# Move the logit-pad memset from Pool to the Vector engine and tighten Pool ordering before the shared-expert low-part subtractions

A Trainium2 kernel in raw Bass, reviewed for correctness before it was run.

## The reference

~~~python
import numpy as np
import jax
import jax.numpy as jnp
def _softmax(x, axis=-1):
    return jax.nn.softmax(x, axis=axis)
def _gelu(x):
    return jax.nn.gelu(x, approximate=True)
def _silu(x):
    return jax.nn.silu(x)
def _sigmoid(x):
    return jax.nn.sigmoid(x)
def _layernorm(x, axis=-1, eps=1e-05):
    m = jnp.mean(x, axis=axis, keepdims=True)
    v = jnp.var(x, axis=axis, keepdims=True)
    return (x - m) / jnp.sqrt(v + eps)
def _scatter_add(tgt, idx, src, axis=0):
    return tgt.at[idx].add(src)
def _segment_sum(src, seg, n):
    return jax.ops.segment_sum(src, seg, n)
kernel_name = 'mk_pixart_resid_d1_seqx_r8_116e7c'
def setup_inputs(seed: int=0):
    np.random.seed(seed)
    _w = jnp.asarray
    def _rec_inputs():
        import jax
        import jax.numpy as jnp
        _rk = jax.random.key(seed)
        x = -0.0002928 + 1 * jax.random.normal(jax.random.fold_in(_rk, 1), (8, 128, 256), jnp.float32)
        _lenS = 128 - jax.random.randint(jax.random.fold_in(_rk, 7), (8,), 0, max(1, 128 // 4) + 1, jnp.int32)
        _lenS2 = 128 - jax.random.randint(jax.random.fold_in(_rk, 8), (8,), 0, max(1, 128 // 4) + 1, jnp.int32)
        _ctx_2048P = jax.random.normal(jax.random.fold_in(_rk, 11), (8, 16, 256), jnp.float32)
        _ctx_2048c = jax.random.dirichlet(jax.random.fold_in(_rk, 511), 0.3 * jnp.ones((16,), jnp.float32), (8, 128))
        _ctx_2048t = jnp.einsum('bsk,bkd->bsd', _ctx_2048c, _ctx_2048P)
        _ctx_2048t = _ctx_2048t * jax.lax.rsqrt(jnp.mean(jnp.square(_ctx_2048t)) + 1e-12) * 0.953939
        ctx_2048 = -1.39393e-06 + 0.999914 * (_ctx_2048t + 0.3 * jax.random.normal(jax.random.fold_in(_rk, 611), (8, 128, 256), jnp.float32))
        itok_B_779_1933 = jax.random.randint(jax.random.fold_in(_rk, 12), (8,), 779, 1934, jnp.int32)
        return (x, ctx_2048, itok_B_779_1933)
    x, ctx_2048, itok_B_779_1933 = _rec_inputs()
    def _L0_xcond_setup():
        import jax, jax.numpy as jnp
        import numpy as np
        NUM_HEADS = 8
        HEAD_DIM = 64
        AVG_K_LENGTH = 20
        SCALE = 1.0 / (HEAD_DIM ** 0.5 * float(np.log(AVG_K_LENGTH)))
        key = jax.random.key(seed)
        k1, k2, k3, k4 = jax.random.split(key, 4)
        B, HD, LQ, LK = (4, NUM_HEADS * HEAD_DIM, 256, 256)
        q = jax.random.normal(k1, (B, HD, LQ), dtype=jnp.float32)
        k = jax.random.normal(k2, (B, HD, LK), dtype=jnp.float32)
        v = jax.random.normal(k3, (B, HD, LK), dtype=jnp.float32)
        k_length = jax.random.randint(k4, (B,), 64, LK + 1, dtype=jnp.int32)
        return {'q': q, 'k': k, 'v': v, 'k_length': k_length}
    _L0_xcond_all = _L0_xcond_setup()
    _L0_xcond_in = {k: v for k, v in _L0_xcond_all.items() if k in ()}
    del _L0_xcond_all
    def _L0_ffn_setup():
        import jax, jax.numpy as jnp
        import numpy as np
        B, S, D = (4, 256, 256)
        E = 8
        H = 352
        CAP_F = 1.0
        def _moe(x, Wg, W1, W3, W2, sw1, sw3, sw2):
            b, sl, d = x.shape
            T = b * sl
            C = int(CAP_F * T / E)
            xt = x.reshape(T, d)
            probs = jax.nn.softmax(xt @ Wg, axis=-1)
            eidx = jnp.argmax(probs, axis=-1)
            gate = jnp.take_along_axis(probs, eidx[:, None], 1)[:, 0]
            oh = jax.nn.one_hot(eidx, E, dtype=jnp.int32)
            pos = (jnp.cumsum(oh, axis=0) * oh).sum(-1) - 1
            keep = pos < C
            flat = jnp.where(keep, eidx * C + pos, E * C)
            xd = jnp.zeros((E * C, d), x.dtype).at[flat].set(xt, mode='drop')
            xd = xd.reshape(E, C, d)
            h = jax.nn.silu(jnp.einsum('ecd,edh->ech', xd, W1)) * jnp.einsum('ecd,edh->ech', xd, W3)
            oe = jnp.einsum('ech,ehd->ecd', h, W2).reshape(E * C, d)
            out = jnp.take(oe, jnp.minimum(flat, E * C - 1), axis=0)
            out = out * (gate * keep.astype(x.dtype))[:, None]
            shared = jax.nn.silu(xt @ sw1) * (xt @ sw3) @ sw2
            return (out + shared).reshape(b, sl, d)
        key = jax.random.key(seed)
        ks = jax.random.split(key, 8)
        s = lambda fan: 1.0 / np.sqrt(fan)
        return {'x': jax.random.normal(ks[0], (B, S, D), jnp.float32), 'Wg': jax.random.normal(ks[1], (D, E), jnp.float32) * s(D), 'W1': jax.random.normal(ks[2], (E, D, H), jnp.float32) * s(D), 'W3': jax.random.normal(ks[3], (E, D, H), jnp.float32) * s(D), 'W2': jax.random.normal(ks[4], (E, H, D), jnp.float32) * s(H), 'sw1': jax.random.normal(ks[5], (D, H), jnp.float32) * s(D), 'sw3': jax.random.normal(ks[6], (D, H), jnp.float32) * s(D), 'sw2': jax.random.normal(ks[7], (H, D), jnp.float32) * s(H)}
    _L0_ffn_all = _L0_ffn_setup()
    _L0_ffn_in = {k: v for k, v in _L0_ffn_all.items() if k in ('Wg', 'W1', 'W3', 'W2', 'sw1', 'sw3', 'sw2')}
    del _L0_ffn_all
    return {'x': x, 'ctx_2048': ctx_2048, 'itok_B_779_1933': itok_B_779_1933, 'L0_ffn_Wg': _L0_ffn_in['Wg'], 'L0_ffn_W1': _L0_ffn_in['W1'], 'L0_ffn_W3': _L0_ffn_in['W3'], 'L0_ffn_W2': _L0_ffn_in['W2'], 'L0_ffn_sw1': _L0_ffn_in['sw1'], 'L0_ffn_sw3': _L0_ffn_in['sw3'], 'L0_ffn_sw2': _L0_ffn_in['sw2']}
def reference(x, ctx_2048, itok_B_779_1933, L0_ffn_Wg, L0_ffn_W1, L0_ffn_W3, L0_ffn_W2, L0_ffn_sw1, L0_ffn_sw3, L0_ffn_sw2):
    import jax
    import jax.numpy as jnp
    def _L0_xcond_ref(q, k, v, k_length):
        import jax, jax.numpy as jnp
        import numpy as np
        NUM_HEADS = 8
        HEAD_DIM = 64
        AVG_K_LENGTH = 20
        SCALE = 1.0 / (HEAD_DIM ** 0.5 * float(np.log(AVG_K_LENGTH)))
        b, hd, lq = q.shape
        lk = k.shape[-1]
        d = hd // NUM_HEADS
        qh = q.reshape(b, NUM_HEADS, d, lq)
        kh = k.reshape(b, NUM_HEADS, d, lk)
        vh = v.reshape(b, NUM_HEADS, d, lk)
        s = SCALE * jnp.log(k_length.astype(jnp.float32))[:, None, None, None]
        attn = jnp.einsum('bhdq,bhdk->bhqk', qh, kh)
        attn = jax.nn.softmax(s * attn, axis=-1)
        out = jnp.einsum('bhqk,bhdk->bhdq', attn, vh)
        return out.reshape(b, hd, lq)
    def _L0_ffn_ref(x, Wg, W1, W3, W2, sw1, sw3, sw2):
        import jax, jax.numpy as jnp
        import numpy as np
        B, S, D = (4, 256, 256)
        E = 8
        H = 352
        CAP_F = 1.0
        def _moe(x, Wg, W1, W3, W2, sw1, sw3, sw2):
            b, sl, d = x.shape
            T = b * sl
            C = int(CAP_F * T / E)
            xt = x.reshape(T, d)
            probs = jax.nn.softmax(xt @ Wg, axis=-1)
            eidx = jnp.argmax(probs, axis=-1)
            gate = jnp.take_along_axis(probs, eidx[:, None], 1)[:, 0]
            oh = jax.nn.one_hot(eidx, E, dtype=jnp.int32)
            pos = (jnp.cumsum(oh, axis=0) * oh).sum(-1) - 1
            keep = pos < C
            flat = jnp.where(keep, eidx * C + pos, E * C)
            xd = jnp.zeros((E * C, d), x.dtype).at[flat].set(xt, mode='drop')
            xd = xd.reshape(E, C, d)
            h = jax.nn.silu(jnp.einsum('ecd,edh->ech', xd, W1)) * jnp.einsum('ecd,edh->ech', xd, W3)
            oe = jnp.einsum('ech,ehd->ecd', h, W2).reshape(E * C, d)
            out = jnp.take(oe, jnp.minimum(flat, E * C - 1), axis=0)
            out = out * (gate * keep.astype(x.dtype))[:, None]
            shared = jax.nn.silu(xt @ sw1) * (xt @ sw3) @ sw2
            return (out + shared).reshape(b, sl, d)
        return _moe(x, Wg, W1, W3, W2, sw1, sw3, sw2)
    x = x + _L0_xcond_ref(_layernorm(x, axis=-1), ctx_2048, ctx_2048, itok_B_779_1933)
    x = x + _L0_ffn_ref(_layernorm(x, axis=-1), L0_ffn_Wg, L0_ffn_W1, L0_ffn_W3, L0_ffn_W2, L0_ffn_sw1, L0_ffn_sw3, L0_ffn_sw2)
    return x
_drawn_inputs = setup_inputs
def setup_inputs(seed=0):
    import zlib
    import numpy as np
    out = dict(_drawn_inputs(seed))
    spreads = {}
    factors = {}
    for name, (base, spread) in spreads.items():
        noise = np.random.default_rng([zlib.crc32(name.encode()), seed]).standard_normal(out[name].shape)
        drawn = base * np.exp(spread * noise) if base else spread * noise
        out[name] = jnp.asarray(drawn.astype(out[name].dtype))
    for name, factor in factors.items():
        out[name] = (out[name] * factor).astype(out[name].dtype)
    return out
~~~

## The kernel before

This version failed with a data race:

~~~text
RaceCondition: Serialization hazard (Pool instruction with Q7 core 6 writing SBUF partitions 96-111 then Pool instruction with Q7 core 0 writing SBUF partitions 96-111): the earlier instruction is Pool instruction #61 and engine Pool is only synchronized with Pool instructions through #60 when the current instruction issues; two Q7 cores both reading, or both writing, the same 16 SBUF partitions at the same time can corrupt data and hang the Pool engine (seen on trn2 hardware). Make the Pool engine wait for the earlier instruction's completion before it issues the current one.
Earlier instruction:
I-264 :  PL TensorScalarPtr wait:S[x_shift]>=6 out=[dt.float32@rk_set+1290:[[2064, 128], [1, 256]]] in=[dt.float32@xs_set+1280:[[2048, 128], [1, 256]], dt.float32@rstd2_set+5:[[8, 128], [1, 1]], dt.float32@mrs2_set+5:[[8, 128], [1, 1]]] op0=AluOpType.mult reverse0=False op1=AluOpType.add reverse1=False apply_transpose=False is_tensor_scalar_addr=False is_scalar_tensor_tensor=False is_tensor_tensor_scan=False negate_second_output=False  update:S[x2_made]++1
Current instruction:
I-268 :  PL Memset wait:S[k_made]>=12 out=[dt.float32@late_set+198144:[[2048, 32], [1, 512]]] mode=Const constant=0  update:S[lgt_set]++1
~~~

Parts that the change does not touch are left out, as marked.

~~~python
from contextlib import ExitStack
import concourse.bass as bass
import numpy as np
from concourse import mybir
F32 = mybir.dt.float32
F32R = mybir.dt.float32r
BF16 = mybir.dt.bfloat16
I32 = mybir.dt.int32
U32 = mybir.dt.uint32
ALU = mybir.AluOpType
ACT = mybir.ActivationFunctionType
AX_X = mybir.AxisListType.X
P = 128
B, D = 8, 256
H, HD = 8, 16
NH = B * H
NG = NH // 4
E, C, F = 8, 128, 352
DC = D // P
FC = 3
FL = F - 2 * P
SCALE = 1.0 / (64 ** 0.5 * float(np.log(20)))
EPS = 1e-5
HEADS = (0, 2, 5, 7, 1, 3, 4, 6)
ROWS = 32
NS = 3
NPT = 3
LAG = 7
FIRST = 12
UNREAD_FIRST = 13
UNREAD = {0: 4, 2: 4, 4: 4, 6: 3, 7: 2, 8: 2, 9: 2}
TURNS = NH // 2
CHUNKS = ((0, 1), (1, 2), (2, 4), (4, 6), (6, B))
EAGER = 2
LATE = {2: 3, 3: 7, 4: 14}
IDENT, TRI, ECOL, NUMBER = 0, P, 2 * P, 2 * P + B * E
OWN, SHIFT = NUMBER + B, NUMBER + B + 2
CONST_COLS = SHIFT + 2
WG = E
S1, S3, S2 = 0, DC * (F + WG), DC * (F + WG) + DC * F
SCOLS = S2 + FC * D
W1, W3, W2 = 0, DC * F, 2 * DC * F
WCOLS = W2 + FC * D
UP_HALVES = ((W1, W3), (W3, W2))
NW = 5
DW = D + 2
NO_TOKEN = 4 * B * P
LOADS = ((0, 1), (1, 2), (2, 4), (4, E))
END = TURNS + LAG
def turns(offset, *last):
    return [4 * b + offset for b in range(B - len(last))] + [END + n for n in last]
WEIGH = [(2 * m + LAG + 3, 2 * m + LAG + 4) for m in range(NG - 1)] + [(END, END)]
OUT_COPY, OUT_TURN, OUT_SCALE = turns(LAG + 6, 3), turns(LAG + 7, 4), turns(LAG + 7, 5)
OUT_BACK, OUT_ADD, STATS = turns(LAG + 8, 6), turns(LAG + 8, 7), turns(LAG + 8, 7)
TRSTD, TNORM = turns(LAG + 9, 8), turns(LAG + 9, 9)
TTURN, THI, TLOW = turns(LAG + 10, 10), turns(LAG + 10, 11), turns(LAG + 10, 12)
TAIL = END + 3
SHARED_SPLIT = 14
SHARED_PIECES = [(n * SCOLS // 6, (n + 1) * SCOLS // 6) for n in range(6)]
VALUES = [2 * n for n in range(B // 2)]
MROW = [4 * b + 4 for b in range(B)]
X_USERS = sorted((t, kind, b) for kind, of in (("maxima", MROW), ("output", OUT_TURN), ("back", OUT_BACK),
                                               ("tokens", TTURN)) for b, t in enumerate(of))
ROUTE = ("lmax", "ldif", "cand", "first", "oh", "cum", "pos", "past", "slot", "idx", "rec", "lsum", "ltwo",
         "gate")
ROUTED = ((0, 4), (4, B))
HALF = B // 2
UPS = ((0, 2), (0, 0), (0, 1), (1, 2), (1, 0), (1, 1))
ROWS_OF = (P, P, FL)
def routed(part, step):
    return part * len(ROUTE) + ROUTE.index(step) + 1
def constants():
# ... lines 73 to 76 left out
    c[:, ECOL:NUMBER] = np.tile(E - np.arange(E), B)[None, :]
    c[:, NUMBER:OWN] = P * np.arange(B)[None, :] + r[:, None]
    for half in range(2):
        c[:, OWN + half] = r // HD % 2 == half
        c[:, SHIFT + half] = r % ROWS == HD * (1 - half)
    return c
def block_kernel(nc, x, ctx_in, lens, wg, w1, w3, w2, sw1, sw3, sw2, consts, out):
    with ExitStack() as es:
        def sb(name, shape, dt):
            return es.enter_context(nc.sbuf_tensor(name, shape, dt))
        def sem(name):
            return es.enter_context(nc.semaphore(name))
        xd_dram = nc.dram_tensor("expert_rows", [E * C, DW], F32, kind="Internal").ap()
# ... lines 90 to 141 left out
        with ExitStack() as attention:
            def attend(name, shape):
                return attention.enter_context(nc.sbuf_tensor(name, shape, F32))
# ... lines 145 to 149 left out
        late = sb("late", [P, 4, 4 * P], F32)
        sig, lgt = [late[:, i] for i in range(3)], late[:, 3]
        hThi = sb("hThi", [P, 2, FC, 4 * P], F32R)
        hTlo = sb("hTlo", [P, 2, FC, 4 * P], F32R)
# ... lines 154 to 165 left out
        bank = [es.enter_context(nc.psum_tensor(f"bank{i}", [P, 512], F32)) for i in range(8)]
# ... lines 167 to 187 left out
        cst_copied, len_f, len_ln, len_own = sem("cst_copied"), sem("len_f"), sem("len_ln"), sem("len_own")
        k_eager, k_made, q_eager, q_made = (sem(s) for s in ("k_eager", "k_made", "q_eager", "q_made"))
        q_stats, q_mv, q_ln, q_rstd, q_rs, q_shift = (
            sem(s) for s in ("q_stats", "q_mv", "q_ln", "q_rstd", "q_rs", "q_shift"))
        v_turned, v_copied = sem("v_turned"), sem("v_copied")
        scored, maxed = sem("scored"), sem("maxed")
        nm_turned, nm_row = sem("nm_turned"), sem("nm_row")
        shifted, exped, valued = sem("shifted"), sem("exped"), sem("valued")
        o_copied, o_turned, inverted, scaled, o_back, added = (
            sem(s) for s in ("o_copied", "o_turned", "inverted", "scaled", "o_back", "added"))
        x_stats, x_mv, x_ln, x_rstd, x_shift, x2_made = (
            sem(s) for s in ("x_stats", "x_mv", "x_ln", "x_rstd", "x_shift", "x2_made"))
        x_turned, x_hi, x_lo = sem("x_turned"), sem("x_hi"), sem("x_lo")
        s_hi, s_lo = sem("s_hi"), sem("s_lo")
        up_done, silu_done, lg_copied, lg_turned, h_made = (
            sem(s) for s in ("up_done", "silu_done", "lg_copied", "lg_turned", "h_made"))
        lgt_set = sem("lgt_set")
        route, route_tanh, pos_done = sem("route"), sem("route_tanh"), sem("pos_done")
        h_hi, h_lo_pool, h_lo, down_done, shared_added = (
            sem(s) for s in ("h_hi", "h_lo_pool", "h_lo", "down_done", "shared_added"))
        ew_hi, ew_lo, ew_lo_pool = sem("ew_hi"), sem("ew_lo"), sem("ew_lo_pool")
        xe_turned, xe_hi, xe_lo, eh_turned, eh_copied, e_up, e_silu, e_h, e_down, e_out = (
# ... lines 210 to 216 left out
        def _(sp):
# ... lines 218 to 220 left out
            def load_maxima(b):
                sp.wait_ge(nm_row, b + 1)
                for half in range(2):
                    sp.dma_start(qz[HD * (1 - half):P:ROWS, b, half, :],
                                 mrow[4 * half:4 * half + 4, b % 2, :]).then_inc(ld_m[b % 2], 16)
            def load_expert(e):
# ... lines 227 to 241 left out
            for i in range(1, len(CHUNKS)):
                load_chunk(xs, x, i, ld_x)
                if i >= EAGER:
                    load_chunk(cs, ctx_in, i, ld_ctx)
            s1 = sraw[:, S1:S3].rearrange("p (c f) -> p c f", c=DC)
            sp.dma_start(s1[:, :, 0:F], sw1.rearrange("(c p) f -> p c f", p=P)).then_inc(ld_shared, 16)
            sp.dma_start(s1[:, :, F:], wg.rearrange("(c p) f -> p c f", p=P)).then_inc(ld_shared, 16)
            sp.dma_start(sraw[:, S3:S2].rearrange("p (c f) -> p c f", c=DC),
                         sw3.rearrange("(c p) f -> p c f", p=P)).then_inc(ld_shared, 16)
            sp.dma_start(sraw[:, S2:S2 + 2 * D].rearrange("p (c d) -> p c d", c=2),
                         sw2[0:2 * P].rearrange("(c p) d -> p c d", p=P)).then_inc(ld_shared, 16)
            sp.wait_ge(pad_set, 1)
            sp.dma_start(sraw[0:FL, S2 + 2 * D:], sw2[2 * P:F]).then_inc(ld_shared, 16)
            for b in range(B):
                load_maxima(b)
                if b + 1 < NW:
                    load_expert(b + 1)
                if b + 1 == NW:
                    sp.wait_ge(empty_set, 2)
                    sp.dma_start(xd_dram.rearrange("(n p) d -> p n d", p=P),
                                 zero[:].unsqueeze(1).broadcast_to([P, E, DW])).then_inc(xd_zeroed, 16)
            load_expert(0)
            for e in range(NW, E):
                load_expert(e)
            def store_base(b):
                sp.wait_ge(shared_added, b + 1)
                sp.dma_start(out[b], xs[:, b, :]).then_inc(base_stored, 16)
            for b in range(HALF):
                store_base(b)
            sp.wait_ge(xd_sent, 16 * B)
            xd = xd_dram.rearrange("(n p) d -> p n d", p=P)
            for i, (a, z) in enumerate(LOADS):
                sp.dma_start(xe[:, a:z, :], xd[:, a:z, :]).then_inc(ld_xe[i], 16)
            for b in range(HALF, B):
                store_base(b)
        @block.gpsimd
        def _(pool):
            nc.gpsimd.memset(epst[:], EPS).then_inc(eps_set, 1)
            nc.gpsimd.memset(onesb[:], 1.0).then_inc(ones_set, 1)
            nc.gpsimd.memset(vext[:, :, :, :, HD:], 1.0).then_inc(ones_set, 1)
            def queries(b, half):
                pool.wait_ge(q_shift, chunk_of[b] + 1)
                nc.gpsimd.tensor_scalar(qz[:, b, half, :], xs[:, b, :], rs[:, b, half:half + 1],
                                        mrs[:, b, half:half + 1], ALU.mult, ALU.add).then_inc(q_made, 1)
            def keys(b):
                a, z = CHUNKS[chunk_of[b]]
                pool.wait_ge(ld_ctx[chunk_of[b]], 16)
                for half in range(2):
                    nc.gpsimd.tensor_scalar(kz[:, b, half, :], cs[:, b, :], cst[:, OWN + half:OWN + half + 1],
                                            cst[:, SHIFT + half:SHIFT + half + 1], ALU.mult,
                                            ALU.add).then_inc(k_made, 1)
            pool.wait_ge(ones_set, 2)
            nc.gpsimd.memset(zero[:], 0.0).then_inc(empty_set, 1)
            pool.wait_ge(empty_set, 1)
            nc.gpsimd.memset(zero[:, D:D + 1].bitcast(U32), NO_TOKEN).then_inc(empty_set, 1)
            pool.wait_ge(empty_set, 2)
            nc.gpsimd.memset(sraw[FL:P, S2 + 2 * D:], 0.0).then_inc(pad_set, 1)
            pool.wait_ge(pad_set, 1)
            pool.wait_ge(ld_cst, 16)
            for b in range(EAGER):
                queries(b, 1)
            def token_norm(b):
                pool.wait_ge(x_rstd, b + 1)
                nc.gpsimd.tensor_scalar(mrs2[:, b:b + 1], mv2[:, b, 0:1], rstd2[:, b:b + 1], -1.0, ALU.mult,
                                        ALU.mult).then_inc(x_shift, 1)
                pool.wait_ge(x_shift, b + 1)
                nc.gpsimd.tensor_scalar(x2[:, b, 0:D], xs[:, b, :], rstd2[:, b:b + 1], mrs2[:, b:b + 1],
                                        ALU.mult, ALU.add).then_inc(x2_made, 1)
            def split_shared(i):
                a, z = SHARED_PIECES[i]
                pool.wait_ge(ld_shared, 16 * 5)
                nc.gpsimd.tensor_copy(shi[:, a:z], sraw[:, a:z]).then_inc(s_hi, 1)
                pool.wait_ge(s_hi, i + 1)
                nc.gpsimd.tensor_tensor(slo[:, a:z], sraw[:, a:z], shi[:, a:z].bitcast(F32),
                                        ALU.subtract).then_inc(s_lo, 1)
            for t in range(TAIL):
                for i, begin in LATE.items():
                    if t == begin:
                        for b in range(*CHUNKS[i]):
                            keys(b)
                    if t == begin + 1:
                        for b in range(*CHUNKS[i]):
                            queries(b, 0)
                            queries(b, 1)
                if t in TNORM[:B - 2]:
                    token_norm(TNORM.index(t))
                i, rest = divmod(t - SHARED_SPLIT, 3)
                if rest == 0 and 0 <= i < len(SHARED_PIECES):
                    split_shared(i)
            def send_rows(part):
                a, z = ROUTED[part]
                pool.wait_ge(xd_zeroed, 16)
                pool.wait_ge(x2_made, z)
                pool.wait_ge(numbered, 1)
                pool.wait_ge(route, routed(part, "gate"))
                for b in range(a, z):
                    nc.gpsimd.indirect_dma_start(
                        xd_dram, bass.IndirectOffsetOnAxis(ap=idx_s[:, b:b + 1], axis=0), x2[:, b, :], None,
                        bounds_check=E * C - 1, oob_is_err=False).then_inc(xd_sent, 16)
            def expert_low(e, k):
                a, z = UP_HALVES[k]
                pool.wait_ge(ew_hi, 2 * e + k + 1)
                nc.gpsimd.tensor_tensor(elo[e][:, a:z], wup[e][:, a:z], ehi[e][:, a:z].bitcast(F32),
                                        ALU.subtract).then_inc(ew_lo_pool, 1)
            def shared_low(k):
                half, f = UPS[k]
                rows = ROWS_OF[f]
                pool.wait_ge(h_hi, k + 1)
                nc.gpsimd.tensor_tensor(hTlo[0:rows, half, f], sig[k % 3][0:rows], hThi[0:rows, half, f].bitcast(F32),
                                        ALU.subtract).then_inc(h_lo_pool, 1)
            pool.wait_ge(v_turned, B // 2)
            pool.wait_ge(k_eager, 2 * EAGER)
            pool.wait_ge(k_made, 2 * (B - EAGER))
            nc.gpsimd.memset(lgt[3 * ROWS:P], 0.0).then_inc(lgt_set, 1)
            for k in range(3):
                shared_low(k)
            send_rows(0)
            expert_low(0, 0)
            expert_low(0, 1)
            send_rows(1)
            expert_low(1, 0)
            expert_low(1, 1)
            def number(e):
                return bass.IndirectOffsetOnAxis(ap=xe[:, e, D:D + 1].bitcast(U32), axis=0)
            pool.wait_ge(base_stored, 16 * B)
            for i, (a, z) in enumerate(LOADS):
                pool.wait_ge(ld_xe[i], 16)
                for e in range(a, z):
                    nc.gpsimd.indirect_dma_start(
                        res[:, e, :], None, out_rows, number(e),
                        bounds_check=B * P - 1, oob_is_err=False).then_inc(gathered[e], 16)
            for e in range(E):
                pool.wait_ge(gathered[e], 16)
            for e in range(E):
                pool.wait_ge(e_out, e + 1)
                nc.gpsimd.indirect_dma_start(
                    out_rows, number(e), res[:, e, :], None,
                    bounds_check=B * P - 1, oob_is_err=False).then_inc(out_sent, 16)
            pool.wait_ge(out_sent, 16 * E)
        @block.vector
        def _(dve):
            def query_stats(i):
                a, z = CHUNKS[i]
                dve.wait_ge(ld_x[i], 16)
                for b in range(a, z):
                    nc.vector.bn_stats(st[:, b, :], xs[:, b, :]).then_inc(q_stats, 1)
                for b in range(a, z):
                    dve.wait_ge(q_stats, b + 1)
                    nc.vector.bn_aggr(mv[:, b, :], st[:, b, :]).then_inc(q_mv, 1)
            def query_scales(i):
                a, z = CHUNKS[i]
                wide = [P, z - a, 2]
                dve.wait_ge(q_rstd, i + 1)
                dve.wait_ge(len_own, 1)
                nc.vector.scalar_tensor_tensor(rs[:, a:z, :], rstd[:, a:z].unsqueeze(2).broadcast_to(wide), SCALE,
                                               lnown[:, a:z, :], ALU.mult, ALU.mult).then_inc(q_rs, 1)
                dve.wait_ge(q_rs, i + 1)
                nc.vector.scalar_tensor_tensor(mrs[:, a:z, :], mv[:, a:z, 0:1].broadcast_to(wide), -1.0,
                                               rs[:, a:z, :], ALU.mult, ALU.mult).then_inc(q_shift, 1)
            def eager_queries(b):
                dve.wait_ge(q_rs, chunk_of[b] + 1)
                nc.vector.tensor_scalar(qz[:, b, 0, :], xs[:, b, :], mv[:, b, 0:1], rs[:, b, 0:1],
                                        ALU.subtract, ALU.mult).then_inc(q_eager, 1)
            dve.wait_ge(ld_len, 16)
            nc.vector.tensor_copy(lenf[:], leni[:]).then_inc(len_f, 1)
            query_stats(0)
            dve.wait_ge(ld_cst, 16)
            dve.wait_ge(len_ln, 1)
            nc.vector.tensor_tensor(lnown[:], lnlen[:].unsqueeze(2).broadcast_to([P, B, 2]),
                                    cst[:, OWN:OWN + 2].unsqueeze(1).broadcast_to([P, B, 2]),
                                    ALU.mult).then_inc(len_own, 1)
            query_scales(0)
            eager_queries(0)
            def maximum(n):
                b, i = divmod(n, H)
                h = HEADS[i]
                dve.wait_ge(scored, n + 1)
                if i == 0 and b >= 2:
                    dve.wait_ge(nm_turned, b - 1)
                place = 4 * (h % 2) + h // 2
                scores_bank = bank[n % (2 * NS) if n < FIRST else n % NS]
                nc.vector.tensor_reduce(nm[:, b % 2, :, place], scores_bank[:].rearrange("p (u c) -> p u c", u=2),
                                        AX_X, ALU.max, negate=True).then_inc(maxed, 1)
            def scale_output(b):
                n = b % 2
                rows = turned_out if b < B - 1 else last_out
                dve.wait_ge(o_turned, b + 1)
                nc.vector.reciprocal(rinv[:, n, :].rearrange("p (u h) -> p u h", u=2),
                                     rows[:, :, :, HD]).then_inc(inverted, 1)
                dve.wait_ge(inverted, b + 1)
                if b >= 2:
                    dve.wait_ge(o_back, b - 1)
                nc.vector.tensor_tensor(
                    att[:, n].rearrange("p u (h d) -> p u h d", h=H),
                    rows[:, :, :, 0:HD],
                    rinv[:, n, :].rearrange("p (u h) -> p u h", u=2).unsqueeze(3).broadcast_to([P, 2, H, HD]),
                    ALU.mult).then_inc(scaled, 1)
            def add_attention(b):
                dve.wait_ge(o_back, b + 1)
                nc.vector.tensor_tensor(xs[:, b, :], back if b < B - 1 else last_back, xs[:, b, :],
                                        ALU.add).then_inc(added, 1)
            def token_stats(b):
                dve.wait_ge(added, b + 1)
                nc.vector.bn_stats(st2[:, b, :], xs[:, b, :]).then_inc(x_stats, 1)
                dve.wait_ge(x_stats, b + 1)
                nc.vector.bn_aggr(mv2[:, b, :], st2[:, b, :]).then_inc(x_mv, 1)
            def token_norm(b):
                dve.wait_ge(x_rstd, b + 1)
                nc.vector.tensor_scalar(x2[:, b, 0:D], xs[:, b, :], mv2[:, b, 0:1], rstd2[:, b:b + 1],
                                        ALU.subtract, ALU.mult).then_inc(x2_made, 1)
            def low_tokens(b):
                dve.wait_ge(x_hi, b + 1)
                nc.vector.tensor_tensor(xlo[:, b].rearrange("p c t -> p (c t)"), (X if b < B - 1 else last_bank)[:, 0:D],
                                        xhi[:, b].rearrange("p c t -> p (c t)").bitcast(F32),
                                        ALU.subtract).then_inc(x_lo, 1)
            def choose(part):
                a, z = ROUTED[part]
                wide = [P, z - a, E]
                dve.wait_ge(lg_turned, part + 1)
                nc.vector.tensor_reduce(lmax[:, a:z], logits[:, a:z, :], AX_X, ALU.max).then_inc(route, 1)
                dve.wait_ge(route, routed(part, "lmax"))
                nc.vector.tensor_tensor(ldif[:, a:z, :], logits[:, a:z, :], lmax[:, a:z].unsqueeze(2).broadcast_to(wide),
                                        ALU.subtract).then_inc(route, 1)
                dve.wait_ge(route, routed(part, "ldif"))
                nc.vector.scalar_tensor_tensor(
                    cand[:, a:z, :].rearrange("p b e -> p (b e)"), ldif[:, a:z, :].rearrange("p b e -> p (b e)"), 0.0,
                    cst[:, ECOL + E * a:ECOL + E * z], ALU.is_ge, ALU.mult).then_inc(route, 1)
                dve.wait_ge(route, routed(part, "cand"))
                nc.vector.tensor_reduce(first[:, a:z], cand[:, a:z, :], AX_X, ALU.max).then_inc(route, 1)
                dve.wait_ge(route, routed(part, "first"))
                nc.vector.tensor_tensor(oh[:, a:z, :], cand[:, a:z, :], first[:, a:z].unsqueeze(2).broadcast_to(wide),
                                        ALU.is_equal).then_inc(route, 1)
            def find_rows(part):
                a, z = ROUTED[part]
                dve.wait_ge(pos_done, part + 1)
                nc.vector.tensor_tensor(cum[:, a:z, :], counts[:, E * a:E * z].rearrange("p (b e) -> p b e", e=E),
                                        oh[:, a:z, :], ALU.mult).then_inc(route, 1)
                dve.wait_ge(route, routed(part, "cum"))
                nc.vector.tensor_reduce(pos[:, a:z], cum[:, a:z, :], AX_X, ALU.add).then_inc(route, 1)
                dve.wait_ge(route, routed(part, "pos"))
                nc.vector.tensor_scalar(past[:, a:z], pos[:, a:z], float(C), float(2 * E * C), ALU.is_gt,
                                        ALU.mult).then_inc(route, 1)
                nc.vector.scalar_tensor_tensor(slot[:, a:z], first[:, a:z], -float(C), pos[:, a:z], ALU.mult,
                                               ALU.add).then_inc(route, 1)
                dve.wait_ge(route, routed(part, "slot"))
                nc.vector.scalar_tensor_tensor(idx_s[:, a:z], slot[:, a:z], float(E * C - 1), past[:, a:z], ALU.add,
                                               ALU.add).then_inc(route, 1)
            def weigh_tokens(part):
                a, z = ROUTED[part]
                dve.wait_ge(route_tanh, 2 * part + 2)
                nc.vector.reciprocal(lrec[:, a:z, :], lden[:, a:z, :]).then_inc(route, 1)
                dve.wait_ge(route, routed(part, "rec"))
                nc.vector.tensor_reduce(lsum[:, a:z], lrec[:, a:z, :], AX_X, ALU.add).then_inc(route, 1)
                dve.wait_ge(route, routed(part, "lsum"))
                nc.vector.tensor_scalar(gate[:, a:z], lsum[:, a:z], 2.0, -float(E), ALU.mult, ALU.add).then_inc(route, 1)
                dve.wait_ge(route, routed(part, "ltwo"))
                nc.vector.reciprocal(x2[:, a:z, D + 1:DW], gate[:, a:z].unsqueeze(2)).then_inc(route, 1)
            def shared_hidden(k):
                rows = ROWS_OF[UPS[k][1]]
                dve.wait_ge(silu_done, k + 1)
                nc.vector.tensor_tensor(sig[k % 3][0:rows], u3_bank[k % 3][0:rows, :], sig[k % 3][0:rows],
                                        ALU.mult).then_inc(h_made, 1)
            for t in range(TAIL):
                if t < TURNS:
                    maximum(2 * t)
                    maximum(2 * t + 1)
                if t == 0:
                    query_stats(1)
                if t == 1:
                    query_scales(1)
                    eager_queries(1)
                if t == LAG + 2:
                    nc.vector.tensor_copy(trib[:], cst[:, TRI:TRI + P]).then_inc(cst_copied, 1)
                    nc.vector.tensor_copy(x2[:, :, D:D + 1].bitcast(U32),
                                          cst[:, NUMBER:OWN].unsqueeze(2)).then_inc(numbered, 1)
                for i, begin in LATE.items():
                    if t == begin:
                        query_stats(i)
                    if t == begin + 1:
                        query_scales(i)
                for when, work in ((OUT_SCALE, scale_output), (OUT_ADD, add_attention), (STATS, token_stats),
                                     (TNORM[B - 2:], token_norm), (TLOW[:B - 2], low_tokens)):
                    if t in when:
                        work(when.index(t) + (B - 2 if work is token_norm else 0))
            def shared_low(k):
                half, f = UPS[k]
                rows = ROWS_OF[f]
                dve.wait_ge(h_hi, k + 1)
                nc.vector.tensor_tensor(hTlo[0:rows, half, f], sig[k % 3][0:rows], hThi[0:rows, half, f].bitcast(F32),
                                        ALU.subtract).then_inc(h_lo, 1)
            def shared_add(b):
                dve.wait_ge(down_done, b + 1)
                nc.vector.tensor_tensor(xs[:, b, :], base_bank[b % 2][:, 0:D], xs[:, b, :],
                                        ALU.add).then_inc(shared_added, 1)
            def expert_low(e, k):
                a, z = UP_HALVES[k]
                dve.wait_ge(ew_hi, 2 * e + k + 1)
                nc.vector.tensor_tensor(elo[e % 4][:, a:z], wup[e][:, a:z], ehi[e % 4][:, a:z].bitcast(F32),
                                        ALU.subtract).then_inc(ew_lo, 1)
            def rows_low(e):
                dve.wait_ge(xe_hi, e + 1)
                if e >= 2:
                    dve.wait_ge(e_up, e - 1)
                rows_bank = ht_bank[e] if e < 2 else y_bank[e % 2]
                nc.vector.tensor_tensor(rlo[:, e % 2], rows_bank[:, 0:D], rhi[:, e % 2].bitcast(F32),
                                        ALU.subtract).then_inc(xe_lo, 1)
            def expert_hidden(e):
                dve.wait_ge(e_silu, e + 1)
                if e >= 2:
                    dve.wait_ge(eh_turned, e - 1)
                nc.vector.tensor_tensor(he[:, e % 2, 0:F], eu3_bank[e % 2][:, 0:F], sig[e % 2][:, 0:F],
                                        ALU.mult).then_inc(e_h, 1)
            def expert_out(e):
                dve.wait_ge(gathered[e], 16)
                dve.wait_ge(e_down, e + 1)
                nc.vector.scalar_tensor_tensor(res[:, e, :], y_bank[(e + 1) % 2][:, 0:D], xe[:, e, D + 1:DW],
                                               res[:, e, :], ALU.mult, ALU.add).then_inc(e_out, 1)
            scale_output(B - 1)
            nc.vector.memset(he[:, :, F:], 0.0).then_inc(hpad_set, 1)
            low_tokens(B - 2)
            add_attention(B - 1)
            token_stats(B - 1)
            token_norm(B - 1)
            choose(0)
            low_tokens(B - 1)
            shared_hidden(0)
            shared_hidden(1)
            shared_hidden(2)
            weigh_tokens(0)
            find_rows(0)
            shared_hidden(3)
            choose(1)
            shared_low(3)
            shared_hidden(4)
            find_rows(1)
            weigh_tokens(1)
            shared_low(4)
            shared_hidden(5)
            shared_low(5)
            for b in range(B - 1):
                shared_add(b)
            rows_low(0)
            shared_add(B - 1)
            rows_low(1)
            expert_low(2, 0)
            expert_low(2, 1)
            for e in range(E):
                expert_hidden(e)
                if e >= 2:
                    expert_out(e - 2)
                if e + 2 < E:
                    rows_low(e + 2)
                    if e >= 1:
                        expert_low(e + 2, 0)
                        expert_low(e + 2, 1)
            expert_out(E - 2)
            expert_out(E - 1)
        @block.scalar
        def _(act):
            for i in range(EAGER):
                act.dma_start(cs[:, i, :], ctx_in[i]).then_inc(ld_ctx[i], 16)
            nc.scalar.preload_act_table_set("natural_log_exp_and_others")
            act.wait_ge(eps_set, 1)
            def eager_keys(b):
                act.wait_ge(ld_ctx[b], 16)
                act.wait_ge(ld_cst, 16)
                for half in range(2):
                    nc.scalar.activation(kz[:, b, half, :], cs[:, b, :], ACT.Identity,
                                         scale=cst[:, OWN + half:OWN + half + 1],
                                         bias=cst[:, SHIFT + half:SHIFT + half + 1]).then_inc(k_eager, 1)
            def query_rstd(i):
                a, z = CHUNKS[i]
                act.wait_ge(q_mv, z)
                nc.scalar.activation(lnv[:, a:z], mv[:, a:z, 1], ACT.Ln, bias=epst[:, 0:1]).then_inc(q_ln, 1)
                act.wait_ge(q_ln, i + 1)
                nc.scalar.activation(rstd[:, a:z], lnv[:, a:z], ACT.Exp, scale=-0.5).then_inc(q_rstd, 1)
            def values(n):
                act.wait_ge(v_turned, n + 1)
                if n == 0:
                    act.wait_ge(ones_set, 2)
                nc.scalar.copy(vext[:, 2 * n:2 * n + 2, :, :, 0:HD].rearrange("p b c h d -> p (b c) h d"),
                               O[:].rearrange("p (n h d) -> p n h d", n=4, h=H)).then_inc(v_copied, 1)
            act.wait_ge(len_f, 1)
            nc.scalar.activation(lnlen[:], lenf[:], ACT.Ln).then_inc(len_ln, 1)
            def maxima_rows(b):
                act.wait_ge(nm_turned, b + 1)
                if b >= 2:
                    act.wait_ge(ld_m[b % 2], 32 * (b // 2))
                nc.scalar.copy(mrow[:, b % 2, :], X[0:H, 0:D]).then_inc(nm_row, 1)
            def exponentials(n):
# ... lines 632 to 656 left out
            def shared_silu(k):
                rows = ROWS_OF[UPS[k][1]]
                act.wait_ge(up_done, k + 1)
                if k >= 3:
                    act.wait_ge(h_lo_pool, k - 2)
                nc.scalar.activation(sig[k % 3][0:rows], u1_bank[k % 3][0:rows, :], ACT.Silu).then_inc(silu_done, 1)
            def shared_logits(half):
                act.wait_ge(up_done, UPS.index((half, 2)) + 1)
                act.wait_ge(lgt_set, 1)
                if half:
                    act.wait_ge(lg_turned, half)
                nc.scalar.copy(lgt[FL:FL + E], u1_bank[0][FL:FL + E, :]).then_inc(lg_copied, 1)
            def shared_high(k):
                half, f = UPS[k]
# ... lines 671 to 677 left out
            for t in range(TAIL):
# ... lines 679 to 685 left out
                for when, work in ((OUT_COPY, copy_output), (TRSTD, token_rstd)):
                    if t in when:
                        work(when.index(t))
                if 0 <= t - LAG < TURNS:
                    exponentials(2 * (t - LAG))
                    exponentials(2 * (t - LAG) + 1)
# ... lines 692 to 764 left out
        def _(pe):
# ... lines 766 to 783 left out
            def turn_values(n):
# ... lines 785 to 788 left out
                for b in range(2 * n, 2 * n + 2):
                    pe.wait_ge(ld_ctx[chunk_of[b]], 16)
                    for c in range(2):
                        k = 2 * (b % 2) + c
                        mm = nc.tensor.transpose(O[:, k * P:(k + 1) * P], cs[:, b, c * P:(c + 1) * P], ident)
                mm.then_inc(v_turned, 1)
            def place(n):
                b, i = divmod(n, H)
                first = ROWS * (HEADS[i] // 2)
                return b, HEADS[i] % 2, slice(first, first + ROWS)
            def scores(n, u):
                b, half, rows = place(n)
                scores_bank = bank[n % (2 * NS) if n < FIRST else n % NS]
                if n % H == 0 and u == 0:
                    if b < EAGER:
                        pe.wait_ge(k_eager, 2 * b + 1)
                        pe.wait_ge(q_eager, b + 1)
                    else:
                        pe.wait_ge(k_made, 2 * (b - EAGER + 1))
                        pe.wait_ge(q_made, 2 * (b + 1) - EAGER)
                if n % H == 2 and u == 0 and b < EAGER:
                    pe.wait_ge(k_eager, 2 * (b + 1))
                    pe.wait_ge(q_made, b + 1)
                if n >= 2 * NS and u == 0:
# ... lines 813 to 869 left out
            def turn_tokens(b):
                pe.wait_ge(x2_made, b + 1)
                if b < B - 1:
                    x_free("tokens", b)
# ... lines 874 to 905 left out
            def turn_logits(half):
# ... lines 907 to 909 left out
                for b in range(HALF):
                    mm = nc.tensor.matmul(logits[:, HALF * half + b, :], lgt[3 * ROWS:P, b * P:(b + 1) * P],
                                          cst[3 * ROWS:P, IDENT + 3 * ROWS:IDENT + 3 * ROWS + E], start=True,
                                          stop=True)
                mm.then_inc(lg_turned, 1)
# ... lines 915 to 931 left out
            for t in range(TAIL):
# ... lines 933 to 948 left out
                for part in range(2):
                    for k in range(2):
                        if LAG <= t < TURNS:
                            scores(2 * t + k, part)
                        if 0 <= t - LAG < TURNS:
                            shifted_scores(2 * (t - LAG) + k, part)
                if t == MROW[0]:
# ... lines 956 to 968 left out
            def shared_down(b):
                half, j = divmod(b, HALF)
                if b == 0:
                    pe.wait_ge(h_lo_pool, 3)
                    pe.wait_ge(h_made, 4)
                    pe.wait_ge(lg_copied, 2)
# ... lines 975 to 1074 left out
def kernel(x, ctx_2048, itok_B_779_1933, L0_ffn_Wg, L0_ffn_W1, L0_ffn_W3, L0_ffn_W2, L0_ffn_sw1, L0_ffn_sw3,
# ... lines 1076 to 1084 left out
    for name, a in given.items():
        a = np.ascontiguousarray(a)
        arrays[f"in_{name}"] = a
        args.append(nc.dram_tensor(f"in_{name}", a.shape, mybir.dt.from_np(a.dtype), kind="ExternalInput").ap())
    out = nc.dram_tensor("out", (B, P, D), F32, kind="ExternalOutput").ap()
# ... lines 1090 to 1093 left out
~~~

## The change

The zero fill of `lgt[3 * ROWS:P]` starts at partition 96, so on Pool it is handled by different Q7 cores from the full-width instruction ahead of it. The change gives this fill to the Vector engine at turn `TURNS`, behind the same three waits that free the context buffer. Pool waits for its last token normalisation and then runs the three shared low-part subtractions, each waiting for the one before. The aim is to clear the Pool serialisation hazard without slowing the attention loop.

~~~diff
--- before.py
+++ after.py
@@ -346,14 +346,13 @@
             def shared_low(k):
                 half, f = UPS[k]
                 rows = ROWS_OF[f]
                 pool.wait_ge(h_hi, k + 1)
+                if k:
+                    pool.wait_ge(h_lo_pool, k)
                 nc.gpsimd.tensor_tensor(hTlo[0:rows, half, f], sig[k % 3][0:rows], hThi[0:rows, half, f].bitcast(F32),
                                         ALU.subtract).then_inc(h_lo_pool, 1)
-            pool.wait_ge(v_turned, B // 2)
-            pool.wait_ge(k_eager, 2 * EAGER)
-            pool.wait_ge(k_made, 2 * (B - EAGER))
-            nc.gpsimd.memset(lgt[3 * ROWS:P], 0.0).then_inc(lgt_set, 1)
+            pool.wait_ge(x2_made, B - 2)
             for k in range(3):
                 shared_low(k)
             send_rows(0)
             expert_low(0, 0)
@@ -522,8 +521,13 @@
                 for when, work in ((OUT_SCALE, scale_output), (OUT_ADD, add_attention), (STATS, token_stats),
                                      (TNORM[B - 2:], token_norm), (TLOW[:B - 2], low_tokens)):
                     if t in when:
                         work(when.index(t) + (B - 2 if work is token_norm else 0))
+                if t == TURNS:
+                    dve.wait_ge(v_turned, B // 2)
+                    dve.wait_ge(k_eager, 2 * EAGER)
+                    dve.wait_ge(k_made, 2 * (B - EAGER))
+                    nc.vector.memset(lgt[3 * ROWS:P], 0.0).then_inc(lgt_set, 1)
             def shared_low(k):
                 half, f = UPS[k]
                 rows = ROWS_OF[f]
                 dve.wait_ge(h_hi, k + 1)
~~~

## The check

The check is the build for the chip, then a run in the instruction-level simulator with its race detector on. The run must end, and the outputs must be finite and agree with the reference within bounds. The ways it can end:

A. it passes
B. a data race: two accesses to the same memory (SBUF, PSUM or DRAM) that nothing orders, a PSUM bank conflict among them
C. a semaphore race: a wait that different increments can meet, or an increment or clear that is not ordered with a wait and can change what the wait sees
D. deadlock or hang: instructions wait on each other for ever, whether the build finds the cycle, the simulator stops, or the run times out
E. NaN or inf turns up in an output or on the way
F. wrong values: finite, but they differ from the reference by more than the check allows
G. a read of memory that was never written or still holds another tile's data, or an access out of bounds
H. the build refuses the kernel: no space, an operand or instruction that the hardware rules do not allow, or a check of the builder such as low-precision accumulation
I. the chip stops the program with an error

## The review, before the run

**Pool hazard.** The offending memset has left Pool. The remaining Pool instructions after the loop start at partition 0: `shared_low(0)` covers 96 rows, while `shared_low(1)` and `shared_low(2)` cover 128. The last Pool compute before them is `token_norm(5)` at t=36, since `split_shared` ends at t=29. `pool.wait_ge(x2_made, B - 2)` covers that instruction. The Trainium skill's "GPSIMD Engine Reference" says consecutive Pool instructions do not synchronise the cores and that a completion wait is the cure. `pool.wait_ge(h_lo_pool, k)` is met by Pool's own earlier increments, so it cannot block. Safe.

**`x2_made` has two writers.** Pool makes increments 1 to 6 and DVE makes 7 and 8. DVE runs `token_norm(6)` at t=40, after `low_tokens(5)` at t=37. That call waits `x_hi >= 6`, which follows PE's `turn_tokens(5)` and its `x2_made >= 6`. The sixth increment is therefore always Pool's. Safe.

**DVE memset of `lgt`.** The old waits name every visible reader of `cs`: `v_turned` for PE, `k_eager` for ACT and `k_made` for Pool. That indicates `late` reuses the bytes of `cs`, and DVE now takes the same waits. The totals are 4, 4 and 2*6 = 12, all produced by turns well before 32, so DVE does not stall here. The context loads are ordered through Pool's and ACT's `ld_ctx` waits. The layout lines are hidden, so a small race risk remains.

**Readers of `lgt`.** ACT waits `lgt_set >= 1` before it writes rows 96 to 103. PE's `turn_logits` comes after ACT's copy. Rows 104 to 127 are the zeros. A 32-row DVE memset at partition 96 has no inputs, so the quadrant rule on two SBUF inputs does not apply. Safe.

**`sig` reuse.** ACT's `shared_silu(k)` for k >= 3 waits `h_lo_pool >= k - 2`, and Pool has already waited on `h_hi`. Safe.

**`route` counts: the place that deserves the least trust.** The earlier run stopped at a Pool memset, before DVE reached its routing code, so that code is unproven. `routed(part, step)` is `part * 14 + index + 1`. In `ROUTE` the order is five choose steps, then `cum, pos, past, slot, idx`, then `rec, lsum, ltwo, gate`. All 14 increments per part are visible on DVE: 5 in `choose`, 5 in `find_rows` and 4 in `weigh_tokens`.

The DVE program for part 0 runs `choose(0)`, `low_tokens(B - 1)`, three `shared_hidden` calls, `weigh_tokens(0)`, then `find_rows(0)`.

- After `choose(0)`, `route` is 5.
- `weigh_tokens(0)` issues `reciprocal(lrec...)`, which brings `route` to 6.
- It then executes `dve.wait_ge(route, routed(part, "rec"))`. The index of `rec` is 10, so the wait is for 11.
- The five missing increments come from `find_rows(0)`, which stands behind this wait in the same in-order queue.

Any extra increment from a hidden line would also break part 1, whose numbering starts at 14. Part 1 is in the right order, with `find_rows(1)` before `weigh_tokens(1)`. Part 0 alone contradicts the tuple.

DVE therefore stops at 6. Pool waits in `send_rows(0)` for `route >= 14`. SP waits on `shared_added`, which DVE never reaches. The rest of the kernel depends on these engines. The diff does not touch this order.

**What could come first.** Before everything stalls, ACT, PE and Pool still run the first shared up-projections, high parts and low parts. A race there would be reported ahead of the hang. No visible line suggests one.

**Numerics and shapes.** The change alters neither.

Chances: A 4%, B 7%, C 3%, D 81%, E 1%, F 1%, G 1%, H 1%, I 1%.

Forecast: D

## The result

The version deadlocked.

~~~text
DeadlockException: Deadlock detected!
simulate(): machine quiescent with 20 timeline(s) still parked — deadlock:
  core 0 I-1227: parked on SemWait { wait: SyncWait { sync_type: semaphore, id: 197, ant_name: Some("h_made"), wait_mode: sem_ge_imm, wait_value: Some(4), wait_reg: None }, receive_overhead_ns: 8 }
  core 0 I-1229: parked on DeviceAcquire { device: Engine { engine: Activation, component: WAIT_STAGE }, role: OTHER, parts: DeviceParts { mask: 65535, mode: 0 } }
  core 0 I-1231: parked on DeviceAcquire { device: Engine { engine: Activation, component: WAIT_STAGE }, role: OTHER, parts: DeviceParts { mask: 65535, mode: 0 } }
  core 0 I-1233: parked on DeviceAcquire { device: Engine { engine: Activation, component: WAIT_STAGE }, role: OTHER, parts: DeviceParts { mask: 65535, mode: 0 } }
  core 0 I-138: parked on SemWait { wait: SyncWait { sync_type: semaphore, id: 206, ant_name: Some("shared_added"), wait_mode: sem_ge_imm, wait_value: Some(1), wait_reg: None }, receive_overhead_ns: 0 }
  core 0 I-2236: parked on SemWait { wait: SyncWait { sync_type: semaphore, id: 199, ant_name: Some("route"), wait_mode: sem_ge_imm, wait_value: Some(19), wait_reg: None }, receive_overhead_ns: 12 }
  core 0 I-279: parked on SemWait { wait: SyncWait { sync_type: semaphore, id: 199, ant_name: Some("route"), wait_mode: sem_ge_imm, wait_value: Some(14), wait_reg: None }, receive_overhead_ns: 8 }
  core 0 I-715: parked on SemWait { wait: SyncWait { sync_type: semaphore, id: 199, ant_name: Some("route"), wait_mode: sem_ge_imm, wait_value: Some(11), wait_reg: None }, receive_overhead_ns: 7 }
  core 0 I-717: parked on DeviceAcquire { device: Engine { engine: DVE, component: WAIT_STAGE }, role: OTHER, parts: DeviceParts { mask: 65535, mode: 0 } }
  core 0 I-719: parked on DeviceAcquire { device: Engine { engine: DVE, component: WAIT_STAGE }, role: OTHER, parts: DeviceParts { mask: 65535, mode: 0 } }
  core 0 I-721: parked on DeviceAcquire { device: Engine { engine: DVE, component: WAIT_STAGE }, role: OTHER, parts: DeviceParts { mask: 65535, mode: 0 } }
  core 0 I-723: parked on DeviceAcquire { device: Engine { engine: DVE, component: WAIT_STAGE }, role: OTHER, parts: DeviceParts { mask: 65535, mode: 0 } }
  core 0 I-725: parked on DeviceAcquire { device: Engine { engine: DVE, component: WAIT_STAGE }, role: OTHER, parts: DeviceParts { mask: 65535, mode: 0 } }
  core 0 I-726: parked on DeviceAcquire { device: Engine { engine: DVE, component: WAIT_STAGE }, role: OTHER, parts: DeviceParts { mask: 65535, mode: 0 } }
[cut]
~~~

## The repair

A later version passed the same check. Against the failing version:

~~~diff
--- before.py
+++ after.py
@@ -565,20 +565,20 @@
             low_tokens(B - 2)
             add_attention(B - 1)
             token_stats(B - 1)
             token_norm(B - 1)
             choose(0)
             low_tokens(B - 1)
             shared_hidden(0)
             shared_hidden(1)
             shared_hidden(2)
+            find_rows(0)
             weigh_tokens(0)
-            find_rows(0)
             shared_hidden(3)
             choose(1)
             shared_low(3)
             shared_hidden(4)
             find_rows(1)
             weigh_tokens(1)
             shared_low(4)
             shared_hidden(5)
             shared_low(5)
~~~

## Why

The fault is the order of two neighbouring calls in the Vector engine's program:

```
weigh_tokens(0)
find_rows(0)
```

The semaphore `route` carries a fixed numbering. `routed(part, step)` returns `part * len(ROUTE) + ROUTE.index(step) + 1`, and `ROUTE` has 14 names. The five steps of `choose` come first. Then come `cum`, `pos`, `past`, `slot`, `idx`, which `find_rows` produces, and then `rec`, `lsum`, `ltwo`, `gate`, which `weigh_tokens` produces. A wait on a step's number means what it says only if DVE increments in that order.

The counts for part 0 run as follows.

- `choose(0)` makes five increments, so `route` is 5.
- `weigh_tokens(0)` passes its `route_tanh` wait and issues `nc.vector.reciprocal(lrec[:, a:z, :], lden[:, a:z, :]).then_inc(route, 1)`, so `route` is 6.
- The next line is `dve.wait_ge(route, routed(part, "rec"))`. The index of `rec` is 10, so the wait asks for 11.

In code order the waiter, inside `weigh_tokens(0)`, stands before the holder, `find_rows(0)`, on the same engine. The five missing increments belong to `find_rows(0)`. The Trainium skill's "PSUM — Partial Sum Buffer" gives VectorE's queue as strict FIFO, so nothing behind the wait can overtake it. DVE waits on its own later work for ever.

The report matches. I-715 is parked on `route` with `wait_value: Some(11)`, and only `weigh_tokens(0)` has that number among the visible DVE lines. The entries at the DVE `WAIT_STAGE` fit instructions queued behind it.

The other semaphore waits printed are consequences:

- I-279 asks `route` for 14, which is `routed(0, "gate")`, the Pool wait in `send_rows(0)`.
- I-138 asks `shared_added` for 1, which is SP's `store_base(0)`.
- I-1227 asks `h_made` for 4. The fourth increment is `shared_hidden(3)`, which follows the stuck calls on DVE.
- I-2236 asks `route` for 19, which equals `routed(1, "oh")`. That is the last step of `choose(1)`, also behind the stall. The line that issues this wait is left out.

The repair puts `find_rows(0)` before `weigh_tokens(0)`. The counts are then 5 after `choose(0)`, 6 to 10 through `find_rows(0)`, and 11 to 14 through `weigh_tokens(0)`. Each wait meets the step that it names. Part 1 starts at 14 and already had the right order. This is a cure, and the swap is the whole repair, so no other edit shares the credit.

The change under review did not cause the deadlock. Its moved memset, the `x2_made` wait and the `h_lo_pool` chain remain in the passing version. Pool's wait at `send_rows(0)` stands after `shared_low(0)` to `shared_low(2)`, so this run went beyond the old serialisation hazard without a race report. The call order was probably hidden earlier because `choose(0)` needs `lg_turned`, which depends on logits copied after `lgt_set`, and the earlier run stopped at the Pool memset that increments `lgt_set`.

Two things are not settled. The value of `route` at the stall is not printed, so 6 is a count from the code. The engine of I-1227 is inferred: its neighbours wait on the Activation engine, and the matching ACT line is left out.

## On a chip

The fault would hang a chip too, since the wait for 11 can be met only by instructions behind it in the same in-order queue. The Trainium skill's "Debugging Trainium Hangs" names unsatisfiable semaphore waits as a usual cause of a kernel-level hang. No chip run is shown.

## The review in hindsight

The review was right in both cause and letter. The deciding step was to count past the changed lines: "The index of `rec` is 10, so the wait is for 11", set against a `route` of 6 and against `find_rows(0)` standing behind the wait. The run printed that same 11 on I-715, as well as the 14 predicted for Pool and the `shared_added` wait predicted for SP.

What led there was the remark that the earlier run had stopped before DVE reached its routing code. That made unchanged code as suspect as changed code. The review stated the earlier stop without its proof; the chain from `lgt_set` through the logits copy to `lg_turned` in `choose(0)` would have supplied most of one, since the waits of `turn_logits` are left out.

Its clearance of the Pool ordering and, with a small race risk left open, of the DVE memset agrees with the run, which reported no race before the stall, and with the passing version, which keeps those lines.

## What to carry to other kernels

When one semaphore counts the steps of a chain by position in a list, write out the engine's calls in program order and check that the increments follow the list. A step that waits for a number which only later instructions of the same in-order queue can supply is a deadlock by itself. When a change removes the fault that stopped the last run, review the code behind that point as if it were new, because the stopped run may not have exercised it.
